# Expert-phase item tables read once per two steps on the scalar, tensor and vector engines, with larger tables and a shifted loop start

A Trainium2 kernel in raw Bass, reviewed for correctness before it was run.

## The reference

~~~python
import numpy as np
import jax
import jax.numpy as jnp
def _softmax(x, axis=-1):
    return jax.nn.softmax(x, axis=axis)
def _gelu(x):
    return jax.nn.gelu(x, approximate=True)
def _silu(x):
    return jax.nn.silu(x)
def _sigmoid(x):
    return jax.nn.sigmoid(x)
def _layernorm(x, axis=-1, eps=1e-05):
    m = jnp.mean(x, axis=axis, keepdims=True)
    v = jnp.var(x, axis=axis, keepdims=True)
    return (x - m) / jnp.sqrt(v + eps)
def _scatter_add(tgt, idx, src, axis=0):
    return tgt.at[idx].add(src)
def _segment_sum(src, seg, n):
    return jax.ops.segment_sum(src, seg, n)
kernel_name = 'mk_seq_postln_d1_jaxref_r8_9c6664'
def setup_inputs(seed: int=0):
    np.random.seed(seed)
    _w = jnp.asarray
    def _L0_attn_setup():
        import jax, jax.numpy as jnp
        import numpy as np
        DIM = 128
        key = jax.random.key(seed)
        kx, kw = jax.random.split(key)
        x = jax.random.normal(kx, (4, 256, DIM), dtype=jnp.float32)
        W_qkv = jax.random.normal(kw, (3 * DIM, DIM), dtype=jnp.float32) * DIM ** (-0.5)
        return {'x': x, 'W_qkv': W_qkv}
    _L0_attn_in = _L0_attn_setup()
    def _L0_ffn_setup():
        import jax, jax.numpy as jnp
        import numpy as np
        E, K, D, H = (8, 2, 128, 256)
        B, S = (1, 128)
        def _grouped_swiglu(x_sorted, counts, w1, w2, w3):
            if hasattr(jax.lax, 'ragged_dot'):
                gs = counts.astype(jnp.int32)
                h = jax.nn.silu(jax.lax.ragged_dot(x_sorted, w1, gs)) * jax.lax.ragged_dot(x_sorted, w3, gs)
                return jax.lax.ragged_dot(h, w2, gs)
            pos = jnp.arange(x_sorted.shape[0])
            eid = jnp.searchsorted(jnp.cumsum(counts), pos, side='right')
            out = jnp.zeros((x_sorted.shape[0], w2.shape[-1]), x_sorted.dtype)
            for e in range(w1.shape[0]):
                xm = jnp.where((eid == e)[:, None], x_sorted, 0.0)
                he = jax.nn.silu(xm @ w1[e]) * (xm @ w3[e])
                out = out + he @ w2[e]
            return out
        key = jax.random.key(seed)
        k0, k1, k2, k3, k4 = jax.random.split(key, 5)
        sD = 1.0 / np.sqrt(D)
        sH = 1.0 / np.sqrt(H)
        return {'hidden_states': jax.random.normal(k0, (B, S, D), jnp.float32), 'gate_w': jax.random.normal(k1, (E, D), jnp.float32) * sD, 'w1': jax.random.normal(k2, (E, D, H), jnp.float32) * sD, 'w2': jax.random.normal(k3, (E, H, D), jnp.float32) * sH, 'w3': jax.random.normal(k4, (E, D, H), jnp.float32) * sD}
    _L0_ffn_in = _L0_ffn_setup()
    _d = {'L0_attn_x': _L0_attn_in['x'], 'L0_attn_W_qkv': _L0_attn_in['W_qkv'], 'L0_ffn_gate_w': _L0_ffn_in['gate_w'], 'L0_ffn_w1': _L0_ffn_in['w1'], 'L0_ffn_w2': _L0_ffn_in['w2'], 'L0_ffn_w3': _L0_ffn_in['w3']}
    _x0 = _d['L0_attn_x']
    _d['L0_attn_x'] = jax.random.normal(jax.random.fold_in(jax.random.key(seed), 1), (32, 256, 128), dtype=_x0.dtype)
    del _x0
    return _d
def reference(L0_attn_x, L0_attn_W_qkv, L0_ffn_gate_w, L0_ffn_w1, L0_ffn_w2, L0_ffn_w3):
    def _L0_attn_ref(x, W_qkv):
        import jax, jax.numpy as jnp
        import numpy as np
        DIM = 128
        qkv = jnp.einsum('bnd,ed->bne', x, W_qkv)
        B, N, _ = qkv.shape
        qkv = qkv.reshape(B, N, 3, DIM).transpose(2, 0, 1, 3)
        q, k, v = (qkv[0], qkv[1], qkv[2])
        scale = DIM ** (-0.5)
        attn = jnp.einsum('bnd,bmd->bnm', q * scale, k)
        attn = jax.nn.softmax(attn, axis=-1)
        out = jnp.einsum('bnm,bmd->bnd', attn, v)
        return out
    def _L0_ffn_ref(hidden_states, gate_w, w1, w2, w3):
        import jax, jax.numpy as jnp
        import numpy as np
        E, K, D, H = (8, 2, 128, 256)
        B, S = (1, 128)
        def _grouped_swiglu(x_sorted, counts, w1, w2, w3):
            if hasattr(jax.lax, 'ragged_dot'):
                gs = counts.astype(jnp.int32)
                h = jax.nn.silu(jax.lax.ragged_dot(x_sorted, w1, gs)) * jax.lax.ragged_dot(x_sorted, w3, gs)
                return jax.lax.ragged_dot(h, w2, gs)
            pos = jnp.arange(x_sorted.shape[0])
            eid = jnp.searchsorted(jnp.cumsum(counts), pos, side='right')
            out = jnp.zeros((x_sorted.shape[0], w2.shape[-1]), x_sorted.dtype)
            for e in range(w1.shape[0]):
                xm = jnp.where((eid == e)[:, None], x_sorted, 0.0)
                he = jax.nn.silu(xm @ w1[e]) * (xm @ w3[e])
                out = out + he @ w2[e]
            return out
        x = hidden_states.reshape(-1, D)
        N = x.shape[0]
        scores = jax.nn.softmax(x @ gate_w.T, axis=-1)
        top_scores, sel = jax.lax.top_k(scores, K)
        sel_flat = sel.T.reshape(-1)
        scores_flat = top_scores.T.reshape(-1)
        order = jnp.argsort(sel_flat, stable=True)
        tok_sorted = order % N
        scores_sorted = scores_flat[order]
        counts = jnp.bincount(sel_flat, length=E)
        x_sorted = x[tok_sorted]
        y = _grouped_swiglu(x_sorted, counts, w1, w2, w3)
        weighted = y * scores_sorted[:, None]
        out = jnp.zeros((N, D), x.dtype).at[tok_sorted].add(weighted)
        return out.reshape(hidden_states.shape)
    x = L0_attn_x
    x = _layernorm(x + _L0_attn_ref(x, L0_attn_W_qkv), axis=-1)
    x = _layernorm(x + _L0_ffn_ref(x, L0_ffn_gate_w, L0_ffn_w1, L0_ffn_w2, L0_ffn_w3), axis=-1)
    return x
_drawn_inputs = setup_inputs
def setup_inputs(seed=0):
    import zlib
    import numpy as np
    out = dict(_drawn_inputs(seed))
    spreads = {}
    factors = {}
    for name, (base, spread) in spreads.items():
        noise = np.random.default_rng([zlib.crc32(name.encode()), seed]).standard_normal(out[name].shape)
        drawn = base * np.exp(spread * noise) if base else spread * noise
        out[name] = jnp.asarray(drawn.astype(out[name].dtype))
    for name, factor in factors.items():
        out[name] = (out[name] * factor).astype(out[name].dtype)
    return out
~~~

## The kernel before

This version passed the check below.

Parts that the change does not touch are left out, as marked.

~~~python
from contextlib import ExitStack
import concourse.bass as bass
from concourse import mybir
F32 = mybir.dt.float32
BF16 = mybir.dt.bfloat16
I32 = mybir.dt.int32
U32 = mybir.dt.uint32
ALU = mybir.AluOpType
ACT = mybir.ActivationFunctionType
X = mybir.AxisListType.X
P = 128
EPS = 1e-5
class At:
    def __init__(self, quarter, offset):
        self.quarter, self.offset = quarter, offset
    def __add__(self, n):
        return At(self.quarter, self.offset + n)
    def __sub__(self, n):
        return At(self.quarter, self.offset - n)
    @property
    def number(self):
        return self.quarter * 4 + self.offset
# ... lines 23 to 31 left out
    def valid(self, count):
        return not isinstance(self.quarter, int) or 0 <= self.number < count
def wait(engine, semaphore, value):
    if not isinstance(value, int) or value > 0:
        engine.wait_ge(semaphore, value)
def steps(engine, first_whole, last_whole, last, step):
    turns = (last_whole + 1 - first_whole) // 4
# ... lines 39 to 43 left out
    for n in range(first_whole + 4 * turns, last + 1):
        step(At(0, n))
def pair_path(experts):
    path, start = [], 1
    for a in range(experts - 1):
        rest = [b for b in range(a + 1, experts) if b != start]
        path += [(a, b) for b in [start] + rest]
        start = path[-1][1] if path[-1][1] > a + 1 else experts - 1
    assert len(set(path)) == experts * (experts - 1) // 2
    assert all(set(p) & set(q) for p, q in zip(path, path[1:]))
    return path
def attention_moe(nc, x, w_qkv, gate_w, w1, w2, w3, out):
    BATCHES, N, D = x.shape
    E, _, H = w1.shape
    C = N // P
    TILES = BATCHES * C
    TOKENS = BATCHES * N
    K = 2
    HC = H // P
    PATH = pair_path(E)
    PAIRS = len(PATH)
    ROW = D + E + 1
    TAG = D + E
    BLOCKS = TOKENS // P
    ITEMS = (K * BLOCKS + PAIRS - 1 + 1) // 2 * 2
    DONE_LAG = PAIRS // 2 + 1
    GROUP = 8
    SCALE = float(D) ** -0.5
    WE = 2 * H
    assert D == P and N == 2 * P and H == 2 * P and BATCHES % 4 == 0 and BLOCKS % 4 == 0 and BLOCKS <= P
    assert K * BLOCKS + PAIRS - 1 <= ITEMS and TILES % GROUP == 0
    assert 2 * DONE_LAG >= K + PAIRS - 1
    x_tiles = x.rearrange("b (c p) d -> b p c d", p=P)
    out_rows = out.rearrange("b n d -> (b n) d")
    rows_dram = nc.dram_tensor("rows", [TOKENS, ROW], F32, kind="Internal").ap()
    row_tiles = rows_dram.rearrange("(b c p) r -> b p c r", p=P, c=C)
    with ExitStack() as ctx:
        def sb(name, shape, dt=F32):
            return ctx.enter_context(nc.sbuf_tensor(name, shape, dt))
        def sem(name):
            return ctx.enter_context(nc.semaphore(name))
# ... lines 85 to 88 left out
        ones = sb("ones", [P, P], BF16)
        expert_i = sb("expert_i", [P, E], I32)
        expert_f = sb("expert_f", [P, E])
        one_i = sb("one_i", [P, E], I32)
        bit_i = sb("bit_i", [P, E], I32)
        bit_f = sb("bit_f", [P, E])
        code_i = sb("code_i", [P, PAIRS], I32)
        code_f = sb("code_f", [P, PAIRS])
        has_i = sb("has_i", [P, E, PAIRS], I32)
        has_f = sb("has_f", [P, E, PAIRS])
        item_i = sb("item_i", [P, ITEMS], I32)
        item_f = sb("item_f", [P, ITEMS])
        slot_i = sb("slot_i", [P, BLOCKS], I32)
        slot_f = sb("slot_f", [P, BLOCKS])
        edge_i = sb("edge_i", [P, 1], I32)
        lane_i = sb("lane_i", [P, 1], I32)
        edge_f = sb("edge_f", [P, 2])
        eps_col = sb("eps_col", [P, C])
# ... lines 107 to 114 left out
        w13 = sb("w13", [P, E, 2, H])
        w2s = sb("w2s", [P, E, WE])
        xin = sb("xin", [P, 4, C, D])
        xT = sb("xT", [P, 2, N])
# ... lines 119 to 127 left out
        rstd = sb("rstd", [P, 2, C])
        x1 = sb("x1", [P, 4, C, ROW])
        x1T = sb("x1T", [P, 2, N])
        top = sb("top", [P, 2, C, 8])
# ... lines 132 to 150 left out
        pos_f = sb("pos_f", [P, TILES])
        pos_i = sb("pos_i", [P, TILES], I32)
        posrow_i = sb("posrow_i", [P, TILES], I32)
        posrow = sb("posrow", [P, TILES])
        posblk_i = sb("posblk_i", [P, TILES], I32)
        posblk = sb("posblk", [P, TILES])
        rowhot = sb("rowhot", [P, 2, GROUP, P], BF16)
        blkhot = sb("blkhot", [P, 2, GROUP, BLOCKS], BF16)
        blktok = sb("blktok", [P, 2, GROUP, 2, BLOCKS], BF16)
        tiles_bf = sb("tiles_bf", [P, TILES], BF16)
        lane_f = sb("lane_f", [P, 1])
        sorted_f = sb("sorted_f", [P, BLOCKS])
        below = sb("below", [BLOCKS, PAIRS])
        inside = sb("inside", [BLOCKS, PAIRS])
        among = sb("among", [BLOCKS, E, PAIRS])
        active = sb("active", [BLOCKS, E])
        scan = sb("scan", [BLOCKS, E], BF16)
        cells = sb("cells", [BLOCKS, E])
        past = sb("past", [BLOCKS, ITEMS, E])
        npast = sb("npast", [BLOCKS, ITEMS], BF16)
        cell_i = sb("cell_i", [1, ITEMS], I32)
        blk_i = sb("blk_i", [1, ITEMS], I32)
        exp_i = sb("exp_i", [1, ITEMS], I32)
        pe_tab = sb("pe_tab", [1, ITEMS + 2, 2], I32)
        ve_tab = sb("ve_tab", [1, ITEMS + 2, 2], I32)
        act_tab = sb("act_tab", [1, ITEMS], I32)
        rows_all = sb("rows_all", [P, BLOCKS + 1, ROW])
        xT_all = sb("xT_all", [P, BLOCKS + 1, P])
        row_in = sb("row_in", [P, 4, ROW])
        w_now = sb("w_now", [P, 2, WE])
        act1 = sb("act1", [P, 2, HC * P])
        gated = sb("gated", [P, 4, HC * P])
        stats2 = sb("stats2", [P, 2, 6])
        mv2 = sb("mv2", [P, 4, 2])
        rstd2 = sb("rstd2", [P, 4, 1])
        res = sb("res", [P, 4, D])
        token = sb("token", [P, 4, 1], U32)
        aim_at = sb("aim_at", [P, 4, 1], U32)
        rows_flat = rows_all[:].rearrange("p b r -> p (b r)")
        xT_flat = xT_all[:].rearrange("p b t -> p (b t)")
        w13_flat = w13[:].rearrange("p e j h -> p (e j h)")
        w2_flat = w2s[:].rearrange("p e c -> p (e c)")
        bank = [ctx.enter_context(nc.psum_tensor(f"bank{i}", [P, 512], F32)) for i in range(8)]
        xT_ps = bank[0][:, 0:N]
        yv_ps = bank[1][:, :]
        s_ps = bank[2][:, :].rearrange("p (c n) -> p c n", c=C)
        pT_ps = bank[3][:, :].rearrange("p (m n) -> p m n", m=C)
        o_ps = bank[4][:, 0:C * D].rearrange("p (c d) -> p c d", c=C)
        x1T_ps = bank[5][:, 0:N]
# ... lines 200 to 259 left out
        blocks_before = sem("blocks_before")
        npast_ready = sem("npast_ready")
        cells_ready = sem("cells_ready")
        aimed = sem("aimed")
        items_known = sem("items_known")
        gathered = sems("gathered", 4)
        turned = sem("turned")
        blkT_kept = sem("blkT_kept")
        w_placed = sem("w_placed")
        h_ready = sem("h_ready")
        act_ready = sem("act_ready")
        gated_ready = sem("gated_ready")
        y_ready = sem("y_ready")
        summed = sem("summed")
        stats2_ready = sem("stats2_ready")
        mv2_ready = sem("mv2_ready")
        rstd2_ready = sem("rstd2_ready")
        res_ready = sem("res_ready")
        stored = sems("stored", 4)
        POOL_CONSTANTS = 12 + PAIRS
        WHOLE = (6, 29)
        LAST = BATCHES - 1 + 5
        STEPS = ITEMS // 2
        WHOLE2 = (DONE_LAG + 2, BLOCKS - 5)
        LAST2 = BLOCKS - 1 + DONE_LAG + 2
        def load_values(engine, registers, table, tops):
            engine.load(registers, table)
            return [nc.s_assert_within(engine.snap(r), 0, top, skip_runtime_bounds_check_because=
                                       "an item's expert is below E, its block at most BLOCKS")
                    for r, top in zip(registers, tops)]
        TOP_EXPERT = (E - 1) * WE
        TOP_BLOCK = BLOCKS * P
        TOP_COLUMN = BLOCKS * ROW
        block = ctx.enter_context(nc.Block())
        @block.sync
        def _(sp):
            sp.dma_start(w_in[:], w_qkv.rearrange("(j e) d -> e j d", e=P)).then_inc(w_loaded, 16)
            sp.dma_start(gate_in[:], gate_w).then_inc(w_loaded, 16)
            def load(b):
                wait(sp, hid_ready, (b - 3).number)
                sp.dma_start(xin[:, b.slot], x_tiles[b.number]).then_inc(x_loaded[b.slot], 16)
            def keep(b):
                sp.wait_ge(scored, (b + 1).number)
                sp.dma_start(row_tiles[b.number], x1[:, b.slot]).then_inc(rows_stored[b.slot], 16)
            def step(i):
                if (i + 2).valid(BATCHES):
                    load(i + 2)
                if (i - 5).valid(BATCHES):
                    keep(i - 5)
                if isinstance(i.quarter, int) and i.number == 2:
                    sp.dma_start(w13[:, :, 0, :], w1.rearrange("e d h -> d e h")).then_inc(e_loaded, 16)
                if isinstance(i.quarter, int) and i.number == 4:
                    sp.dma_start(w13[:, :, 1, :], w3.rearrange("e d h -> d e h")).then_inc(e_loaded, 16)
                if isinstance(i.quarter, int) and i.number == 5:
                    for c in range(HC):
                        sp.dma_start(w2s[:, :, c * D:(c + 1) * D],
# ... lines 316 to 320 left out
        def _(pool):
# ... lines 322 to 330 left out
            pool.iota(expert_i[:], [[1, E]], 0, 0).then_inc(made, 1)
            pool.iota(item_i[:], [[1, ITEMS]], 0, 0).then_inc(made, 1)
            pool.iota(slot_i[:], [[P, BLOCKS]], 0, 1).then_inc(made, 1)
            pool.iota(edge_i[:], [[0, 1]], 0, P).then_inc(made, 1)
# ... lines 335 to 339 left out
            def deviation(b):
                pool.wait_ge(mv_ready, (b + 1).number * C)
                pool.tensor_tensor(var[:, 0:C], mv[:, b.half, :, 1], eps_col[:, 0:C], ALU.add).then_inc(var_ready, 1)
                pool.wait_ge(var_ready, (b + 1).number)
                pool.tensor_tensor(rstd[:, b.half, :], var[:, 0:C], minus_half[:, 0:C], ALU.pow)\
                    .then_inc(rstd_ready, 1)
            def score_rows(b):
                pool.wait_ge(rtotal_ready, (b + 1).number)
                pool.tensor_tensor(chosen[:], onehot[:, b.slot, :, 0, :], onehot[:, b.slot, :, 1, :], ALU.add)\
                    .then_inc(chosen_ready, 1)
                pool.wait_ge(chosen_ready, (b + 1).number)
                pool.tensor_tensor(weight[:], chosen[:], expd[:, b.slot], ALU.mult).then_inc(weight_ready, 1)
                pool.wait_ge(weight_ready, (b + 1).number)
                pool.tensor_tensor(x1[:, b.slot, :, D:D + E], weight[:],
                                   rtotal[:, b.slot, :, None].broadcast_to([P, C, E]), ALU.mult)\
                    .then_inc(scored, 1)
            def see(b):
                pool.wait_ge(pairhot_ready, (b + 1).number)
                at = 2 * b.half
                pool.tensor_tensor(seen[:, at + 1], seen[:, at], pairhot[:, b.slot, 0], ALU.add)\
                    .then_inc(seen_ready, 1)
                pool.wait_ge(seen_ready, b.number * C + 1)
                pool.tensor_tensor(seen[:, (at + 2) % 4], seen[:, at + 1], pairhot[:, b.slot, 1], ALU.add)\
                    .then_inc(seen_ready, 1)
            def keep_pairs(b):
                pool.tensor_tensor(pairhot_all[:, bass.ds(b.number * C, C), :], pairhot[:, b.slot],
                                   pairhot[:, b.slot], ALU.mult).then_inc(pairs_kept, 1)
            def step(i):
                if (i - 2).valid(BATCHES):
# ... lines 369 to 377 left out
            for g in range(TILES // GROUP):
                pool.wait_ge(blkhot_ready, g + 1)
                pool.tensor_tensor(blktok[:, g % 2, :, 0, :], blkhot[:, g % 2],
                                   tiles_bf[:, g * GROUP:(g + 1) * GROUP, None].broadcast_to([P, GROUP, BLOCKS]),
                                   ALU.mult).then_inc(tiles_put, 1)
            for s in range(4):
                pool.wait_ge(rows_stored[s], BATCHES // 4 * 16)
            def gather(n):
                pool.wait_ge(aimed, (n + 1).number)
                pool.sem_inc(pool_turns)
                pool.indirect_dma_start(
                    out=row_in[:, n.slot, :], out_offset=None, in_=rows_dram,
                    in_offset=bass.IndirectOffsetOnAxis(ap=aim_at[:, n.slot, :], axis=0))\
                    .then_inc(gathered[n.slot], 16)
            def deviation2(f):
                pool.wait_ge(mv2_ready, (f + 1).number)
                pool.tensor_tensor(var[:, 0:1], mv2[:, f.slot, 1:2], eps_col[:, 0:1], ALU.add).then_inc(var2_ready, 1)
                pool.wait_ge(var2_ready, (f + 1).number)
                pool.tensor_tensor(rstd2[:, f.slot, :], var[:, 0:1], minus_half[:, 0:1], ALU.pow)\
                    .then_inc(rstd2_ready, 1)
            def scatter_out(f):
                pool.wait_ge(res_ready, (f + 1).number)
                pool.sem_inc(pool_turns)
                pool.indirect_dma_start(
                    out=out_rows, in_=res[:, f.slot, :], in_offset=None,
                    out_offset=bass.IndirectOffsetOnAxis(ap=token[:, f.slot, :], axis=0))\
                    .then_inc(stored[f.slot], 16)
            def step2(m):
                if (m + 4).valid(BLOCKS):
                    gather(m + 4)
                if (m - DONE_LAG - 2).valid(BLOCKS):
                    scatter_out(m - DONE_LAG - 2)
                if (m - DONE_LAG).valid(BLOCKS):
                    deviation2(m - DONE_LAG)
            for n in range(4):
                gather(At(0, n))
            steps(pool, *WHOLE2, LAST2, step2)
            for s in range(4):
                pool.wait_ge(stored[s], BLOCKS // 4 * 16)
        @block.scalar
        def _(act):
# ... lines 419 to 442 left out
            def keep_x1T(b):
                act.wait_ge(x1T_ready, (b + 1).number)
                act.activation(x1T[:, b.half], x1T_ps, ACT.Copy).then_inc(x1T_kept, 1)
                act.activation(x1[:, b.slot, :, TAG], slot_f[:, bass.ds(b.number * C, C)], ACT.Copy)
            def exponent_logits(b):
                act.wait_ge(shifted_ready, (b + 1).number)
# ... lines 449 to 457 left out
                    keep_yv(i)
                if (i - 3).valid(BATCHES):
                    keep_x1T(i - 3)
                if (i - 1).valid(BATCHES):
                    keep_pT(i - 1)
                if (i + 1).valid(BATCHES):
                    keep_xT(i + 1)
            keep_xT(At(0, 0))
            steps(act, *WHOLE, LAST, step)
            act.preload_act_table(ACT.Silu)
            for g in range(TILES // GROUP):
                act.wait_ge(blkhot_ready, g + 1)
                act.activation(blktok[:, g % 2, :, 1, :], blkhot[:, g % 2], ACT.Copy, scale=lane_f[:, 0:1])\
                    .then_inc(lanes_put, 1)
            def keep_block(n):
                act.activation(xT_all[:, bass.ds(n.number, 1), :], blkT_ps[n.half][:, None, 0:P], ACT.Copy)\
                    .then_inc(blkT_kept, 1)
                act.activation(rows_all[:, bass.ds(n.number, 1), :], row_in[:, n.slot, None, :], ACT.Copy)
            def silu(m, k):
                act.wait_ge(h_ready, (m.number * 2) + (k + 1))
                act.activation(act1[:, k], h_ps[k][:, 0:HC * P], ACT.Silu).then_inc(act_ready, 1)
            def place_w(k, expert):
                act.activation(w_now[:, k], w13_flat[:, bass.ds(expert, WE)], ACT.Copy).then_inc(w_placed, 1)
            experts = [act.alloc_register(f"expert{k}") for k in range(2)]
            def step2(m):
                if (m + 1).valid(STEPS):
                    expert = load_values(act, experts, act_tab[0:1, bass.ds((m + 1).number * 2, 2)],
                                         [TOP_EXPERT] * 2)
                for k in range(2):
                    if m.valid(STEPS):
                        silu(m, k)
                    if (m + 1).valid(STEPS):
                        place_w(k, expert[k])
                if (m + 2).valid(BLOCKS):
                    keep_block(m + 2)
            for n in range(2):
                act.wait_ge(turned, n + 1)
                keep_block(At(0, n))
            act.wait_ge(e_loaded, 16 * (2 + HC))
            act.wait_ge(items_known, 1)
            expert = load_values(act, experts, act_tab[0:1, 0:2], [TOP_EXPERT] * 2)
            for k in range(2):
                place_w(k, expert[k])
            steps(act, *WHOLE2, LAST2, step2)
        @block.tensor
        def _(pe):
            pe.wait_ge(w_loaded, 32)
            pe.wait_ge(made, 2)
            pe.matmul(bank[0][:, 0:D], w_in[:, 0, :], w_in[:, 1, :], start=True, stop=True).then_inc(prep_ps, 1)
            pe.transpose(bank[1][:, 0:D], w_in[:, 2, :], ident[:]).then_inc(prep_ps, 1)
            pe.transpose(bank[2][:, 0:E], gate_in[:, :], ident[0:E, 0:E]).then_inc(prep_ps, 1)
            pe.wait_ge(prep_sb, 3)
            pe.wait_ge(made, 5)
            pe.wait_ge(made_v, 1)
            def turn_x(b):
                pe.wait_ge(x_loaded[b.slot], 16 * (b.turn + 1))
                for c in range(C):
                    ins = pe.transpose(xT_ps[:, c * P:(c + 1) * P], xin[:, b.slot, c, :], ident[:])
                ins.then_inc(xT_ready, 1)
            def project(b):
                pe.wait_ge(xT_kept, (b + 1).number)
                pe.matmul(yv_ps[:, 0:N], wqk[:], xT[:, b.half, :], start=True, stop=True)
                for c in range(C):
                    ins = pe.matmul(yv_ps[:, N + c * D:N + (c + 1) * D], xT[:, b.half, c * P:(c + 1) * P],
# ... lines 522 to 598 left out
            pe.wait_ge(scan_ready, 1)
            pe.matmul(bank[0][0:BLOCKS, 0:1], before[0:BLOCKS, 0:BLOCKS], scan[:, E - 1:E],
                      start=True, stop=True).then_inc(blocks_before, 1)
            pe.wait_ge(npast_ready, 1)
            pe.matmul(bank[1][0:1, 0:ITEMS], ones[0:BLOCKS, 0:1], npast[:], start=True, stop=True)\
                .then_inc(cells_ready, 1)
            def turn_block(n):
                pe.wait_ge(gathered[n.slot], 16 * (n.turn + 1))
                pe.transpose(blkT_ps[n.half][:, 0:P], row_in[:, n.slot, 0:D], ident[:]).then_inc(turned, 1)
            def up(m, k, column):
                wait(pe, gated_ready, m.number * 2 + (k - 1))
                pe.wait_ge(w_placed, m.number * 2 + (k + 1))
                for c in range(2 * HC):
                    ins = pe.matmul(h_ps[k][:, c * P:(c + 1) * P],
                                    w_now[:, k, c * P:(c + 1) * P],
                                    xT_flat[:, bass.ds(column, P)], start=True, stop=True)
                ins.then_inc(h_ready, 1)
            def down(m, k, expert):
                at = 2 * m.half + k
                for c in range(HC):
                    ins = pe.matmul(y_ps[at][:, 0:D], gated[:, at, c * P:(c + 1) * P],
                                    w2_flat[:, c * D:][:, bass.ds(expert, D)], start=(c == 0), stop=(c == HC - 1))
                ins.then_inc(y_ready, 1)
            items = [pe.alloc_register(f"item{k}_{what}") for k in range(2) for what in ("expert", "column")]
            def step2(m):
                if m.valid(STEPS + 1):
                    value = load_values(pe, items, pe_tab[:].rearrange("o i j -> o (i j)")[
                        0:1, bass.ds(m.number * 4, 4)], [TOP_EXPERT, TOP_BLOCK] * 2)
                if m.valid(STEPS):
                    pe.wait_ge(blkT_kept, (m + 1).number if (m + 1).valid(BLOCKS + 1) else BLOCKS)
                if (m + 2).valid(BLOCKS):
                    turn_block(m + 2)
                for k in range(2):
                    if m.valid(STEPS):
                        up(m, k, value[2 * k + 1])
                    if (m - 1).valid(STEPS):
                        if not m.valid(STEPS):
                            pe.wait_ge(gated_ready, ITEMS - 1 + k)
                        down(m - 1, k, value[2 * k])
            turn_block(At(0, 0))
            turn_block(At(0, 1))
            pe.wait_ge(items_known, 2)
            steps(pe, *WHOLE2, LAST2, step2)
        @block.vector
        def _(ve):
            ve.memset(seen[:], 0.0).then_inc(made_v, 1)
            ve.memset(zeros[:], 0.0)
            ve.memset(one_i[:], 1)
            ve.memset(rows_all[:, BLOCKS, :], 0.0)
            ve.memset(xT_all[:, BLOCKS, :], 0.0)
            ve.memset(pe_tab[:], 0)
            ve.memset(ve_tab[:], 0).then_inc(made_v, 1)
            ve.wait_ge(made, POOL_CONSTANTS)
            ve.wait_ge(made_v, 2)
            ve.tensor_copy(slot_f[:], slot_i[:]).then_inc(made_v, 1)
            ve.tensor_copy(item_f[:], item_i[:])
            ve.tensor_copy(tiles_bf[:], item_i[:, 0:TILES])
            ve.tensor_copy(lane_f[:], lane_i[:])
            ve.tensor_copy(expert_f[:], expert_i[:])
            ve.tensor_copy(code_f[:], code_i[:])
            ve.tensor_copy(edge_f[:, 0:1], edge_i[:])
            ve.tensor_scalar(edge_f[:, 1:2], edge_i[:], float(P), None, ALU.add)
            ve.tensor_tensor(bit_i[:], one_i[:], expert_i[:], ALU.logical_shift_left)
            ve.tensor_tensor(has_i[:], code_i[:, None, :].broadcast_to([P, E, PAIRS]),
                             expert_i[:, :, None].broadcast_to([P, E, PAIRS]), ALU.logical_shift_right)\
                .then_inc(made_v, 1)
            ve.wait_ge(made_v, 4)
            ve.tensor_scalar(has_i[:], has_i[:], 1, None, ALU.bitwise_and)
            ve.tensor_copy(bit_f[:], bit_i[:]).then_inc(made_v, 1)
            ve.wait_ge(made_v, 5)
            ve.tensor_copy(has_f[:], has_i[:]).then_inc(made_v, 1)
            ve.wait_ge(made_v, 6)
            def row_max(b):
                ve.wait_ge(s_ready, (b + 1).number)
                ve.tensor_reduce(nmax[:, b.half, :], s_ps, X, ALU.max, negate=True).then_inc(nmax_ready, 1)
            def choose_a(b):
                if isinstance(b.quarter, int) and b.number == 0:
                    ve.wait_ge(logit_ready, 1)
                for c in range(C):
# ... lines 678 to 692 left out
            def choose_d(b):
                ve.wait_ge(onehot_ready, (b + 1).number)
                ve.tensor_tensor(bits[:], onehot[:, b.slot], bit_f[:, None, None, :].broadcast_to([P, C, K, E]),
                                 ALU.mult).then_inc(bits_ready, 1)
            def choose_e(b):
                ve.wait_ge(bits_ready, (b + 1).number)
                ve.tensor_reduce(code[:], bits[:].rearrange("p c k e -> p c (k e)"), X, ALU.add)\
                    .then_inc(code_ready, 1)
            def choose_f(b):
# ... lines 702 to 705 left out
            def place_a(b):
                ve.wait_ge(rank_ready, (b + 1).number)
                if (b + 1).valid(BATCHES):
                    ve.wait_ge(logit_ready, (b + 2).number)
                ve.tensor_tensor(picked[:], rank_ps, pairhot[:, b.slot], ALU.mult).then_inc(picked_ready, 1)
            def place_b(b):
                ve.wait_ge(picked_ready, (b + 1).number)
                ve.tensor_reduce(rank_all[:, bass.ds(b.number * C, C)], picked[:], X, ALU.add)\
                    .then_inc(ranked, 1)
            def invert_total(b):
# ... lines 716 to 721 left out
            def residual(b):
# ... lines 723 to 725 left out
                for c in range(C):
                    ins = ve.scalar_tensor_tensor(out=hid[:, b.half, c, :], in0=o_ps[:, c, :],
                                                  scalar=rinv[:, b.half, c:c + 1],
                                                  in1=xin[:, b.slot, c, :], op0=ALU.mult, op1=ALU.add)
                ins.then_inc(hid_ready, 1)
            def statistics(b):
# ... lines 732 to 737 left out
            def normalise(b):
                ve.wait_ge(rstd_ready, (b + 1).number)
                wait(ve, rows_stored[b.slot], b.turn * 16)
                for c in range(C):
                    ins = ve.tensor_scalar(x1[:, b.slot, c, 0:D], hid[:, b.half, c, :],
                                           mv[:, b.half, c, 0:1], rstd[:, b.half, c:c + 1],
                                           ALU.subtract, ALU.mult)
                ins.then_inc(x1_ready, 1)
            def step(i):
# ... lines 747 to 779 left out
            made_steps = [0]
            def tabled(ins):
                made_steps[0] += 1
                ins.then_inc(table, 1)
                ve.wait_ge(table, made_steps[0])
            ve.wait_ge(count_ready, 1)
            tabled(ve.tensor_copy(count[:], bank[6][:, 0:PAIRS]))
            tabled(ve.tensor_tensor_scan(upto[:], count[:], zeros[:], 0.0, ALU.add, ALU.add))
            tabled(ve.tensor_tensor(start[:], upto[:], count[:], ALU.subtract))
            ve.wait_ge(pairs_kept, BATCHES)
            ve.wait_ge(ranked, BATCHES)
            tabled(ve.tensor_tensor(started[:], pairhot_all[:], start[:, None, :].broadcast_to([P, TILES, PAIRS]),
                                    ALU.mult))
            tabled(ve.tensor_reduce(pos_f[:], started[:], X, ALU.add))
            tabled(ve.tensor_tensor(pos_i[:], pos_f[:], rank_all[:], ALU.add))
            ve.tensor_scalar(posblk_i[:], pos_i[:], P.bit_length() - 1, None, ALU.logical_shift_right)
            tabled(ve.tensor_scalar(posrow_i[:], pos_i[:], P - 1, None, ALU.bitwise_and))
            ve.tensor_copy(posblk[:], posblk_i[:])
            tabled(ve.tensor_copy(posrow[:], posrow_i[:]))
            for g in range(TILES // GROUP):
                wait(ve, group_done, g - 1)
# ... lines 801 to 806 left out
            ve.wait_ge(group_done, TILES // GROUP)
            tabled(ve.tensor_copy(sorted_f[:], bank[2][:, BLOCKS:2 * BLOCKS]))
            tabled(ve.scalar_tensor_tensor(out=sorted_f[:], in0=bank[2][:, 0:BLOCKS], scalar=float(P),
                                           in1=sorted_f[:], op0=ALU.mult, op1=ALU.add))
            def aim(n):
                ve.tensor_scalar(aim_at[:, n.slot, :], sorted_f[:, bass.ds(n.number, 1)], 1.0, None, ALU.mult)\
                    .then_inc(aimed, 1)
            for n in range(4):
                aim(At(0, n))
            tabled(ve.tensor_scalar(below[:], start[0:BLOCKS], edge_f[0:BLOCKS, 1:2], None, ALU.is_lt))
            tabled(ve.scalar_tensor_tensor(out=inside[:], in0=upto[0:BLOCKS], scalar=edge_f[0:BLOCKS, 0:1],
                                           in1=below[:], op0=ALU.is_gt, op1=ALU.mult))
            tabled(ve.tensor_tensor(among[:], has_f[0:BLOCKS], inside[:, None, :].broadcast_to([BLOCKS, E, PAIRS]),
                                    ALU.mult))
            tabled(ve.tensor_reduce(active[:], among[:], X, ALU.max))
            ve.tensor_tensor_scan(scan[:], active[:], zeros[0:BLOCKS, 0:E], 0.0, ALU.add, ALU.add)\
                .then_inc(scan_ready, 1)
            ve.wait_ge(scan_ready, 1)
            ve.wait_ge(blocks_before, 1)
            tabled(ve.tensor_tensor(cells[:], scan[:], bank[0][0:BLOCKS, 0:1].broadcast_to([BLOCKS, E]), ALU.add))
            tabled(ve.tensor_tensor(past[:], cells[:, None, :].broadcast_to([BLOCKS, ITEMS, E]),
                                    item_f[0:BLOCKS, :, None].broadcast_to([BLOCKS, ITEMS, E]), ALU.is_le))
            with nc.allow_low_precision(reason="counts up to 8"):
                ve.tensor_reduce(npast[:], past[:], X, ALU.add).then_inc(npast_ready, 1)
            ve.wait_ge(cells_ready, 1)
            tabled(ve.tensor_copy(cell_i[:], bank[1][0:1, 0:ITEMS]))
            ve.tensor_scalar(act_tab[:], cell_i[:], E - 1, WE.bit_length() - 1,
                             ALU.bitwise_and, ALU.logical_shift_left).then_inc(items_known, 1)
            ve.tensor_scalar(exp_i[:], cell_i[:], E - 1, None, ALU.bitwise_and)
            tabled(ve.tensor_scalar(blk_i[:], cell_i[:], E.bit_length() - 1, None, ALU.logical_shift_right))
            ve.tensor_copy(pe_tab[:, 2:, 0], act_tab[:])
            ve.tensor_scalar(pe_tab[:, 0:ITEMS, 1], blk_i[:], float(P), None, ALU.mult).then_inc(items_known, 1)
            tabled(ve.tensor_scalar(ve_tab[:, 2:, 0], blk_i[:], float(ROW), None, ALU.mult))
            tabled(ve.scalar_tensor_tensor(out=ve_tab[:, 2:, 1], in0=exp_i[:], scalar=float(D),
                                           in1=ve_tab[:, 2:, 0], op0=ALU.add, op1=ALU.add))
            def multiply(m, k):
                ve.wait_ge(act_ready, m.number * 2 + (k + 1))
                ve.tensor_tensor(gated[:, 2 * m.half + k], act1[:, k], h_ps[k][:, HC * P:2 * HC * P], ALU.mult)\
                    .then_inc(gated_ready, 1)
            def add_up(m, k, column, score):
                ve.wait_ge(y_ready, m.number * 2 + (k + 1))
                wait(ve, summed, m.number * 2 + k)
                rows = rows_flat[:, bass.ds(column, D)]
                ve.scalar_tensor_tensor(out=rows, in0=y_ps[2 * m.half + k][:, 0:D],
                                        scalar=rows_flat[:, bass.ds(score, 1)], in1=rows,
                                        op0=ALU.mult, op1=ALU.add).then_inc(summed, 1)
            def statistics2(f):
                if f.valid(BLOCKS) and isinstance(f.quarter, int) and f.number + DONE_LAG > STEPS:
                    ve.wait_ge(summed, ITEMS)
                else:
                    ve.wait_ge(summed, (f + DONE_LAG).number * 2)
                ve.bn_stats(stats2[:, f.half, :], rows_all[:, bass.ds(f.number, 1), 0:D].rearrange("p o d -> p (o d)"))\
                    .then_inc(stats2_ready, 1)
            def finish(f):
                ve.wait_ge(rstd2_ready, (f + 1).number)
                wait(ve, stored[f.slot], f.turn * 16)
                ve.tensor_scalar(token[:, f.slot, :], rows_flat[:, bass.ds(f.number * ROW + TAG, 1)], 1.0, None,
                                 ALU.mult)
                ve.tensor_scalar(res[:, f.slot, :], rows_flat[:, bass.ds(f.number * ROW, D)],
                                 mv2[:, f.slot, 0:1], rstd2[:, f.slot, :], ALU.subtract, ALU.mult)\
                    .then_inc(res_ready, 1)
            def aggregate2(f):
                ve.bn_aggr(mv2[:, f.slot, :], stats2[:, f.half, :]).then_inc(mv2_ready, 1)
            items = [ve.alloc_register(f"item{k}_{what}") for k in range(2) for what in ("column", "score")]
            def step2(m):
                if (m - 1).valid(STEPS):
                    value = load_values(ve, items, ve_tab[:].rearrange("o i j -> o (i j)")[
                        0:1, bass.ds(m.number * 4, 4)], [TOP_COLUMN, TOP_COLUMN + ROW - 1] * 2)
                for k in range(2):
                    if m.valid(STEPS):
                        multiply(m, k)
                    if k == 0 and (m + 4).valid(BLOCKS):
                        aim(m + 4)
                    if (m - 1).valid(STEPS):
                        add_up(m - 1, k, value[2 * k], value[2 * k + 1])
                if (m - DONE_LAG).valid(BLOCKS):
                    statistics2(m - DONE_LAG)
                    ve.wait_ge(stats2_ready, (m - DONE_LAG + 1).number)
                if (m - DONE_LAG - 1).valid(BLOCKS):
                    finish(m - DONE_LAG - 1)
                if (m - DONE_LAG).valid(BLOCKS):
                    aggregate2(m - DONE_LAG)
            steps(ve, *WHOLE2, LAST2, step2)
_INS = ["L0_attn_x", "L0_attn_W_qkv", "L0_ffn_gate_w", "L0_ffn_w1", "L0_ffn_w2", "L0_ffn_w3"]
def kernel(**inputs):
    import numpy as _np
    import concourse.bacc as _bacc
    from concourse import mybir as _mybir
    from concourse.bass_utils import run_bass_kernel_spmd as _run
    nc = _bacc.Bacc("TRN2", target_bir_lowering=False, num_devices=1)
    arrays, args = {}, []
    for name in _INS:
        a = _np.ascontiguousarray(inputs[name])
        arrays[f"in_{name}_dram"] = a
        args.append(nc.dram_tensor(f"in_{name}_dram", a.shape, _mybir.dt.from_np(a.dtype), kind="ExternalInput").ap())
    shape = inputs["L0_attn_x"].shape
    args.append(nc.dram_tensor("out_0_dram", shape, _mybir.dt.float32, kind="ExternalOutput").ap())
    attention_moe(nc, *args)
# ... lines 905 to 907 left out
~~~

## The change

The expert phase read its item tables (expert, block column, score offset) into registers on every step. This version reads twice as many entries at once, on every second step, so that each register load is paid half as often on ACT, PE and VE. The tables gain two padding items so that the last wide read stays inside them. The rolled loop now starts on an even step, and PE waits for transposed blocks once per two steps.

~~~diff
--- before.py
+++ after.py
@@ -170,11 +170,11 @@
         npast = sb("npast", [BLOCKS, ITEMS], BF16)
         cell_i = sb("cell_i", [1, ITEMS], I32)
         blk_i = sb("blk_i", [1, ITEMS], I32)
         exp_i = sb("exp_i", [1, ITEMS], I32)
-        pe_tab = sb("pe_tab", [1, ITEMS + 2, 2], I32)
-        ve_tab = sb("ve_tab", [1, ITEMS + 2, 2], I32)
-        act_tab = sb("act_tab", [1, ITEMS], I32)
+        pe_tab = sb("pe_tab", [1, ITEMS + 4, 2], I32)
+        ve_tab = sb("ve_tab", [1, ITEMS + 4, 2], I32)
+        act_tab = sb("act_tab", [1, ITEMS + 2], I32)
         rows_all = sb("rows_all", [P, BLOCKS + 1, ROW])
         xT_all = sb("xT_all", [P, BLOCKS + 1, P])
         row_in = sb("row_in", [P, 4, ROW])
         w_now = sb("w_now", [P, 2, WE])
@@ -279,9 +279,10 @@
         POOL_CONSTANTS = 12 + PAIRS
         WHOLE = (6, 29)
         LAST = BATCHES - 1 + 5
         STEPS = ITEMS // 2
-        WHOLE2 = (DONE_LAG + 2, BLOCKS - 5)
+        WHOLE2 = (DONE_LAG + 3, BLOCKS - 5)
+        assert WHOLE2[0] % 2 == 0
         LAST2 = BLOCKS - 1 + DONE_LAG + 2
         def load_values(engine, registers, table, tops):
             engine.load(registers, table)
             return [nc.s_assert_within(engine.snap(r), 0, top, skip_runtime_bounds_check_because=
@@ -477,26 +478,27 @@
                 act.wait_ge(h_ready, (m.number * 2) + (k + 1))
                 act.activation(act1[:, k], h_ps[k][:, 0:HC * P], ACT.Silu).then_inc(act_ready, 1)
             def place_w(k, expert):
                 act.activation(w_now[:, k], w13_flat[:, bass.ds(expert, WE)], ACT.Copy).then_inc(w_placed, 1)
-            experts = [act.alloc_register(f"expert{k}") for k in range(2)]
+            experts = [act.alloc_register(f"expert{k}") for k in range(4)]
+            expert = []
             def step2(m):
-                if (m + 1).valid(STEPS):
-                    expert = load_values(act, experts, act_tab[0:1, bass.ds((m + 1).number * 2, 2)],
-                                         [TOP_EXPERT] * 2)
+                if m.half == 1 and (m + 1).valid(STEPS):
+                    expert[:] = load_values(act, experts, act_tab[0:1, bass.ds((m + 1).number * 2, 4)],
+                                            [TOP_EXPERT] * 4)
                 for k in range(2):
                     if m.valid(STEPS):
                         silu(m, k)
                     if (m + 1).valid(STEPS):
-                        place_w(k, expert[k])
+                        place_w(k, expert[(m + 1).half * 2 + k])
                 if (m + 2).valid(BLOCKS):
                     keep_block(m + 2)
             for n in range(2):
                 act.wait_ge(turned, n + 1)
                 keep_block(At(0, n))
             act.wait_ge(e_loaded, 16 * (2 + HC))
             act.wait_ge(items_known, 1)
-            expert = load_values(act, experts, act_tab[0:1, 0:2], [TOP_EXPERT] * 2)
+            expert[:] = load_values(act, experts, act_tab[0:1, 0:4], [TOP_EXPERT] * 4)
             for k in range(2):
                 place_w(k, expert[k])
             steps(act, *WHOLE2, LAST2, step2)
         @block.tensor
@@ -618,24 +620,25 @@
                 for c in range(HC):
                     ins = pe.matmul(y_ps[at][:, 0:D], gated[:, at, c * P:(c + 1) * P],
                                     w2_flat[:, c * D:][:, bass.ds(expert, D)], start=(c == 0), stop=(c == HC - 1))
                 ins.then_inc(y_ready, 1)
-            items = [pe.alloc_register(f"item{k}_{what}") for k in range(2) for what in ("expert", "column")]
+            items = [pe.alloc_register(f"item{k}_{what}") for k in range(4) for what in ("expert", "column")]
+            value = []
             def step2(m):
-                if m.valid(STEPS + 1):
-                    value = load_values(pe, items, pe_tab[:].rearrange("o i j -> o (i j)")[
-                        0:1, bass.ds(m.number * 4, 4)], [TOP_EXPERT, TOP_BLOCK] * 2)
-                if m.valid(STEPS):
-                    pe.wait_ge(blkT_kept, (m + 1).number if (m + 1).valid(BLOCKS + 1) else BLOCKS)
+                if m.half == 0 and m.valid(STEPS + 1):
+                    value[:] = load_values(pe, items, pe_tab[:].rearrange("o i j -> o (i j)")[
+                        0:1, bass.ds(m.number * 4, 8)], [TOP_EXPERT, TOP_BLOCK] * 4)
+                if m.half == 0 and m.valid(STEPS):
+                    pe.wait_ge(blkT_kept, (m + 2).number if (m + 2).valid(BLOCKS + 1) else BLOCKS)
                 if (m + 2).valid(BLOCKS):
                     turn_block(m + 2)
                 for k in range(2):
                     if m.valid(STEPS):
-                        up(m, k, value[2 * k + 1])
+                        up(m, k, value[4 * m.half + 2 * k + 1])
                     if (m - 1).valid(STEPS):
                         if not m.valid(STEPS):
                             pe.wait_ge(gated_ready, ITEMS - 1 + k)
-                        down(m - 1, k, value[2 * k])
+                        down(m - 1, k, value[4 * m.half + 2 * k])
             turn_block(At(0, 0))
             turn_block(At(0, 1))
             pe.wait_ge(items_known, 2)
             steps(pe, *WHOLE2, LAST2, step2)
@@ -646,8 +649,9 @@
             ve.memset(one_i[:], 1)
             ve.memset(rows_all[:, BLOCKS, :], 0.0)
             ve.memset(xT_all[:, BLOCKS, :], 0.0)
             ve.memset(pe_tab[:], 0)
+            ve.memset(act_tab[:], 0)
             ve.memset(ve_tab[:], 0).then_inc(made_v, 1)
             ve.wait_ge(made, POOL_CONSTANTS)
             ve.wait_ge(made_v, 2)
             ve.tensor_copy(slot_f[:], slot_i[:]).then_inc(made_v, 1)
@@ -829,17 +833,17 @@
             with nc.allow_low_precision(reason="counts up to 8"):
                 ve.tensor_reduce(npast[:], past[:], X, ALU.add).then_inc(npast_ready, 1)
             ve.wait_ge(cells_ready, 1)
             tabled(ve.tensor_copy(cell_i[:], bank[1][0:1, 0:ITEMS]))
-            ve.tensor_scalar(act_tab[:], cell_i[:], E - 1, WE.bit_length() - 1,
+            ve.tensor_scalar(act_tab[:, 0:ITEMS], cell_i[:], E - 1, WE.bit_length() - 1,
                              ALU.bitwise_and, ALU.logical_shift_left).then_inc(items_known, 1)
             ve.tensor_scalar(exp_i[:], cell_i[:], E - 1, None, ALU.bitwise_and)
             tabled(ve.tensor_scalar(blk_i[:], cell_i[:], E.bit_length() - 1, None, ALU.logical_shift_right))
-            ve.tensor_copy(pe_tab[:, 2:, 0], act_tab[:])
+            ve.tensor_copy(pe_tab[:, 2:ITEMS + 2, 0], act_tab[:, 0:ITEMS])
             ve.tensor_scalar(pe_tab[:, 0:ITEMS, 1], blk_i[:], float(P), None, ALU.mult).then_inc(items_known, 1)
-            tabled(ve.tensor_scalar(ve_tab[:, 2:, 0], blk_i[:], float(ROW), None, ALU.mult))
-            tabled(ve.scalar_tensor_tensor(out=ve_tab[:, 2:, 1], in0=exp_i[:], scalar=float(D),
-                                           in1=ve_tab[:, 2:, 0], op0=ALU.add, op1=ALU.add))
+            tabled(ve.tensor_scalar(ve_tab[:, 2:ITEMS + 2, 0], blk_i[:], float(ROW), None, ALU.mult))
+            tabled(ve.scalar_tensor_tensor(out=ve_tab[:, 2:ITEMS + 2, 1], in0=exp_i[:], scalar=float(D),
+                                           in1=ve_tab[:, 2:ITEMS + 2, 0], op0=ALU.add, op1=ALU.add))
             def multiply(m, k):
                 ve.wait_ge(act_ready, m.number * 2 + (k + 1))
                 ve.tensor_tensor(gated[:, 2 * m.half + k], act1[:, k], h_ps[k][:, HC * P:2 * HC * P], ALU.mult)\
                     .then_inc(gated_ready, 1)
@@ -866,20 +870,21 @@
                                  mv2[:, f.slot, 0:1], rstd2[:, f.slot, :], ALU.subtract, ALU.mult)\
                     .then_inc(res_ready, 1)
             def aggregate2(f):
                 ve.bn_aggr(mv2[:, f.slot, :], stats2[:, f.half, :]).then_inc(mv2_ready, 1)
-            items = [ve.alloc_register(f"item{k}_{what}") for k in range(2) for what in ("column", "score")]
+            items = [ve.alloc_register(f"item{k}_{what}") for k in range(4) for what in ("column", "score")]
+            value = []
             def step2(m):
-                if (m - 1).valid(STEPS):
-                    value = load_values(ve, items, ve_tab[:].rearrange("o i j -> o (i j)")[
-                        0:1, bass.ds(m.number * 4, 4)], [TOP_COLUMN, TOP_COLUMN + ROW - 1] * 2)
+                if m.half == 0 and m.valid(STEPS + 1):
+                    value[:] = load_values(ve, items, ve_tab[:].rearrange("o i j -> o (i j)")[
+                        0:1, bass.ds(m.number * 4, 8)], [TOP_COLUMN, TOP_COLUMN + ROW - 1] * 4)
                 for k in range(2):
                     if m.valid(STEPS):
                         multiply(m, k)
                     if k == 0 and (m + 4).valid(BLOCKS):
                         aim(m + 4)
                     if (m - 1).valid(STEPS):
-                        add_up(m - 1, k, value[2 * k], value[2 * k + 1])
+                        add_up(m - 1, k, value[4 * m.half + 2 * k], value[4 * m.half + 2 * k + 1])
                 if (m - DONE_LAG).valid(BLOCKS):
                     statistics2(m - DONE_LAG)
                     ve.wait_ge(stats2_ready, (m - DONE_LAG + 1).number)
                 if (m - DONE_LAG - 1).valid(BLOCKS):
~~~

## The check

The check is the build for the chip, then a run in the instruction-level simulator with its race detector on. The run must end, and the outputs must be finite and agree with the reference within bounds. The ways it can end:

A. it passes
B. a data race: two accesses to the same memory (SBUF, PSUM or DRAM) that nothing orders, a PSUM bank conflict among them
C. a semaphore race: a wait that different increments can meet, or an increment or clear that is not ordered with a wait and can change what the wait sees
D. deadlock or hang: instructions wait on each other for ever, whether the build finds the cycle, the simulator stops, or the run times out
E. NaN or inf turns up in an output or on the way
F. wrong values: finite, but they differ from the reference by more than the check allows
G. a read of memory that was never written or still holds another tile's data, or an access out of bounds
H. the build refuses the kernel: no space, an operand or instruction that the hardware rules do not allow, or a check of the builder such as low-precision accumulation
I. the chip stops the program with an error

## The review, before the run

Sizes: BLOCKS=64, PAIRS=28, ITEMS=156, STEPS=78, DONE_LAG=15. `WHOLE2` becomes (18, 59). `steps` then makes 10 trips of four steps, covering 18..57, with 0..17 unrolled before and 58..80 after. Every shift is valid inside the loop: m-17 >= 1 and m+4 <= 61.

**Table bounds.** PE and VE load 8 words at `m.number * 4` for even m up to 78, so words 312..319 of (156+4)*2=320. ACT's last load is at m=75, entries 152..155 of 158. All fit.

**Table contents.** Rows 0 and 1 (in `pe_tab` the expert column only) and rows 158 and 159 are zero from the memsets. The slices `2:ITEMS + 2` and `act_tab[:, 0:ITEMS]` have matching lengths. The extra `ve.memset(act_tab[:], 0)` precedes the `made_v` increment that VE waits for. ACT reads only after `items_known`, so there is no unwritten read and no race.

**PE and VE indices.** `4 * m.half + 2 * k` selects row 2m+k for both parities. The load is at even m and the uses are at m and m+1. With the body starting at 18, each load precedes its uses within one trip. The tail starts at 58, which also reloads first.

**The thinned blkT_kept wait.** At even m, PE waits for m+2, which means `keep_block(m+1)` has run. That covers `turn_block(m+2)` (needs m+1) and `turn_block(m+3)` on the next step (needs m+2). Each block has at least two experts, so step m only uses blocks up to m and `up` is covered too.

There is no cycle. `keep_block(m+1)` ends ACT step m-1, which needs only `up(m-1, k)`, already issued by PE. At m=0 the two prologue keeps supply 2. At m=62 the wait is 64, supplied by ACT step 61, and from m=64 it stays at BLOCKS.

**Other buffers.** Waits on `gated_ready`, `w_placed`, `act_ready`, `y_ready` and `summed` are unchanged, as is reuse of `w_now`, `act1`, `gated` and `row_in`.

**Least trusted: ACT's `expert` list.** ACT loads at odd m for steps m+1 and m+2, through `if m.half == 1 and (m + 1).valid(STEPS)`. It uses `expert[(m + 1).half * 2 + k]`. Odd m uses entries 0 and 1 just loaded. Even m uses entries 2 and 3 loaded on the previous step.

The rolled body is traced as 18, 19, 20, 21. Its first step is even and uses entries 2 and 3 before any load in the body. At trace time these list entries are the values made at unrolled m=17, words 38 and 39, which are the experts of step 19.

`load_values` returns `engine.snap(r)`, a value fixed when it is taken. The load at m=21 rewrites the registers and makes new values, but the traced instruction at the top of the body still names the old ones.

- Trip 0, m=18: places weights for step 19 with step 19's experts, correct.
- Trip 1, m=22: places weights for step 23, again with step 19's experts.
- Trips 2 to 9: the same for steps 27, 31, ..., 55.

That makes nine steps, 18 items, whose `w_now` can hold another expert's w1 and w3. PE's `down` and VE's `add_up` use the right expert and score, so the product mixes experts. The affected blocks receive finite but wrong contributions before the final layernorm. About 292 tokens per pair means 2 to 3 blocks per pair, so experts do change between step 19 and steps 23..55.

`assert WHOLE2[0] % 2 == 0` protects PE and VE, whose loads are on even steps. ACT would need an odd start. The fault disappears only if a snapped value re-reads its source register in place.

**Remaining doubts.** One load into eight registers, and more live registers, might meet a builder limit. No line shown settles that. Nothing here creates NaN: wrong offsets still stay at or below `TOP_EXPERT`.

Chances: A 17%, B 2%, C 1%, D 2%, E 1%, F 68%, G 2%, H 6%, I 1%.

Forecast: F

## The result

The version gave wrong values.

~~~text
output 0 (32, 256, 128): relative error 1.046e-01 (under 2e-2 is asked for); farthest at (20, 70, 118): 0.897784411907196 for -1.5782628059387207
~~~

## The repair

A later version passed the same check. Against the failing version:

~~~diff
--- before.py
+++ after.py
@@ -258,19 +258,18 @@
         group_done = sem("group_done")
         scan_ready = sem("scan_ready")
         blocks_before = sem("blocks_before")
         npast_ready = sem("npast_ready")
         cells_ready = sem("cells_ready")
         aimed = sem("aimed")
         items_known = sem("items_known")
         gathered = sems("gathered", 4)
         turned = sem("turned")
-        blkT_kept = sem("blkT_kept")
         w_placed = sem("w_placed")
         h_ready = sem("h_ready")
         act_ready = sem("act_ready")
         gated_ready = sem("gated_ready")
         y_ready = sem("y_ready")
         summed = sem("summed")
         stats2_ready = sem("stats2_ready")
         mv2_ready = sem("mv2_ready")
         rstd2_ready = sem("rstd2_ready")
@@ -465,37 +464,36 @@
                     keep_xT(i + 1)
             keep_xT(At(0, 0))
             steps(act, *WHOLE, LAST, step)
             act.preload_act_table(ACT.Silu)
             for g in range(TILES // GROUP):
                 act.wait_ge(blkhot_ready, g + 1)
                 act.activation(blktok[:, g % 2, :, 1, :], blkhot[:, g % 2], ACT.Copy, scale=lane_f[:, 0:1])\
                     .then_inc(lanes_put, 1)
             def keep_block(n):
-                act.activation(xT_all[:, bass.ds(n.number, 1), :], blkT_ps[n.half][:, None, 0:P], ACT.Copy)\
-                    .then_inc(blkT_kept, 1)
+                act.activation(xT_all[:, bass.ds(n.number, 1), :], blkT_ps[n.half][:, None, 0:P], ACT.Copy)
                 act.activation(rows_all[:, bass.ds(n.number, 1), :], row_in[:, n.slot, None, :], ACT.Copy)
             def silu(m, k):
                 act.wait_ge(h_ready, (m.number * 2) + (k + 1))
                 act.activation(act1[:, k], h_ps[k][:, 0:HC * P], ACT.Silu).then_inc(act_ready, 1)
             def place_w(k, expert):
                 act.activation(w_now[:, k], w13_flat[:, bass.ds(expert, WE)], ACT.Copy).then_inc(w_placed, 1)
             experts = [act.alloc_register(f"expert{k}") for k in range(4)]
             expert = []
             def step2(m):
-                if m.half == 1 and (m + 1).valid(STEPS):
+                if m.half == 0 and (m + 1).valid(STEPS):
                     expert[:] = load_values(act, experts, act_tab[0:1, bass.ds((m + 1).number * 2, 4)],
                                             [TOP_EXPERT] * 4)
                 for k in range(2):
                     if m.valid(STEPS):
                         silu(m, k)
                     if (m + 1).valid(STEPS):
-                        place_w(k, expert[(m + 1).half * 2 + k])
+                        place_w(k, expert[m.half * 2 + k])
                 if (m + 2).valid(BLOCKS):
                     keep_block(m + 2)
             for n in range(2):
                 act.wait_ge(turned, n + 1)
                 keep_block(At(0, n))
             act.wait_ge(e_loaded, 16 * (2 + HC))
             act.wait_ge(items_known, 1)
             expert[:] = load_values(act, experts, act_tab[0:1, 0:4], [TOP_EXPERT] * 4)
             for k in range(2):
@@ -621,25 +619,23 @@
                     ins = pe.matmul(y_ps[at][:, 0:D], gated[:, at, c * P:(c + 1) * P],
                                     w2_flat[:, c * D:][:, bass.ds(expert, D)], start=(c == 0), stop=(c == HC - 1))
                 ins.then_inc(y_ready, 1)
             items = [pe.alloc_register(f"item{k}_{what}") for k in range(4) for what in ("expert", "column")]
             value = []
             def step2(m):
                 if m.half == 0 and m.valid(STEPS + 1):
                     value[:] = load_values(pe, items, pe_tab[:].rearrange("o i j -> o (i j)")[
                         0:1, bass.ds(m.number * 4, 8)], [TOP_EXPERT, TOP_BLOCK] * 4)
-                if m.half == 0 and m.valid(STEPS):
-                    pe.wait_ge(blkT_kept, (m + 2).number if (m + 2).valid(BLOCKS + 1) else BLOCKS)
-                if (m + 2).valid(BLOCKS):
-                    turn_block(m + 2)
                 for k in range(2):
                     if m.valid(STEPS):
                         up(m, k, value[4 * m.half + 2 * k + 1])
+                    if k == 0 and (m + 2).valid(BLOCKS):
+                        turn_block(m + 2)
                     if (m - 1).valid(STEPS):
                         if not m.valid(STEPS):
                             pe.wait_ge(gated_ready, ITEMS - 1 + k)
                         down(m - 1, k, value[4 * m.half + 2 * k])
             turn_block(At(0, 0))
             turn_block(At(0, 1))
             pe.wait_ge(items_known, 2)
             steps(pe, *WHOLE2, LAST2, step2)
         @block.vector
~~~

## Which parts matter

Each of these was run through the same check:

- the repair without its part at lines 267 to 267 (from `blkT_kept = sem("blkT_kept")`) of the failing version: passed the check
- only the part of the repair at lines 474 to 475 (from `act.activation(xT_all[:, bass.ds(n.number, 1), :], blkT_ps[n.half][:, `) of the failing version: deadlocked ("DeadlockException: Deadlock detected! / simulate(): machine quiescent with 11 timeline(s) still parked — deadlock: /   core 0 I-1199: parked on SemWait { wait: SyncWait { sync_type: semaphore, id: 173, ant_name: Some("h_ready"), wait_mode: sem_ge_imm, wait_value: Some(1), wait_reg: None }, receive_overhead_ns: 8 }")
- only the part of the repair at lines 492 to 492 (from `place_w(k, expert[(m + 1).half * 2 + k])`) of the failing version: gave wrong values ("output 0 (32, 256, 128): relative error 2.324e-01 (under 2e-2 is asked for); farthest at (25, 255, 34): -0.26805222034454346 for 2.2216596603393555")
- only the part of the repair at lines 630 to 633 (from `if m.half == 0 and m.valid(STEPS):`) of the failing version: failed with a data race ("RaceCondition: Single-core race (core 0) / READ(row_in) without proper synchronization with prior op WRITE(row_in) that updates gathered2 to 16, but this READ only waited on gathered2 >= 0. The prior op is SDMA packets on SWDGE queue 0 (qPoolDynamic) engines 0,1,2,3,4,5,6,7,8,9,10,11,12,13,14,15 (#2 on engine 0). / Prior Instruction I-500 :  PL DMACopy out=[dt.float32@row_in_set+274:[[548, 128], [1, 137]]] in=[dt.float32@rows_set:[[137, 8192], [1, 137]], dt.uint32@aim_at_set+2:[[4, 128], [1, 1]], R[Pool_last_index_498]] queue=qPoolDynamic mode=Copy oob_i")
- the repair without its part at lines 485 to 485 (from `if m.half == 1 and (m + 1).valid(STEPS):`) of the failing version: gave wrong values ("output 0 (32, 256, 128): relative error 2.324e-01 (under 2e-2 is asked for); farthest at (25, 255, 34): -0.26805222034454346 for 2.2216596603393555")
- the repair without its part at lines 637 to 637 (from `if (m - 1).valid(STEPS):`) of the failing version: failed with a data race ("RaceCondition: Single-core race (core 0) / READ(row_in) without proper synchronization with prior op WRITE(row_in) that updates gathered2 to 16, but this READ only waited on gathered2 >= 0. The prior op is SDMA packets on SWDGE queue 0 (qPoolDynamic) engines 0,1,2,3,4,5,6,7,8,9,10,11,12,13,14,15 (#2 on engine 0). / Prior Instruction I-500 :  PL DMACopy out=[dt.float32@row_in_set+274:[[548, 128], [1, 137]]] in=[dt.float32@rows_set:[[137, 8192], [1, 137]], dt.uint32@aim_at_set+2:[[4, 128], [1, 1]], R[Pool_last_index_498]] queue=qPoolDynamic mode=Copy oob_i")

## Why

The fault is in ACT's `step2`. The load is taken at odd steps, `if m.half == 1 and (m + 1).valid(STEPS):`, and its result is kept in the list `expert` across steps. The use is `place_w(k, expert[(m + 1).half * 2 + k])`. An odd step uses entries 0 and 1, just loaded. An even step uses entries 2 and 3, loaded on the step before.

In unrolled code this is correct. `WHOLE2 = (DONE_LAG + 3, BLOCKS - 5)` is (18, 59), since BLOCKS is 64, PAIRS 28 and DONE_LAG 15. `turns` is (59 + 1 - 18) // 4 = 10, so the loop covers steps 18 to 57 and its body is traced once for four steps, the first of them even.

That first step runs before any load in the body. While that step is traced, `expert` still holds the values snapped at unrolled step 17, whose load starts at entry 18 * 2 = 36. Entries 2 and 3 are therefore items 38 and 39, the experts of step 19.

The body's own later loads make new values through `engine.snap(r)`. The instructions already traced at the top of the body do not name them. Python's list is updated at trace time; no value is carried over the back edge.

Trip 0 is right by coincidence: step 18 places weights for step 19. Trips 1 to 9 run steps 22, 26, ..., 54 and place the weights of steps 23, 27, ..., 55 with an old expert number. That is nine steps, 18 of 156 items. `down` and `add_up` use the right expert and score, so finite products with wrong w1 and w3 enter the rows. This agrees with a relative error of 1.046e-01.

Two lines of the repair remove it, as a pair. `if m.half == 0 and (m + 1).valid(STEPS):` puts a load at the first step of the body. `place_w(k, expert[m.half * 2 + k])` then takes entries 0 and 1 on the loading step and 2 and 3 on the next. Every value is now made and used within one trip. The last load, at m = 76, reads entries 154 to 157 of the 158 in `act_tab`. This is a cure.

The runs show that the new index does not serve without the load condition. That the load condition does not serve without the new index is read from the code: even steps would take the experts of step m + 2 and odd steps those of step m. The repair without the load condition gave wrong values. The new index alone gave wrong values too, with the same 2.324e-01. There, even steps take the experts of step m (the body's first step an old value again) and odd steps those of step m + 2 where m + 1 is wanted, so nearly every step is shifted and the error is larger.

The rest of the repair drops `blkT_kept` and moves `turn_block`. It is unrelated to the fault. The two runs with 2.324e-01 differ in exactly these lines and report the same error at the same place.

The runs that split it:
- With the increment removed but the wait kept, PE at step 0 waits for `blkT_kept` ahead of `up`. ACT's first `silu` is parked on `h_ready` at 1, which only that `up` raises.
- With the early `turn_block` removed and none put back, nothing waits for the gather of block 2 or any later block before `row_in` is read, hence the race on `gathered2`.
- Leaving the unused `sem("blkT_kept")` in place passed.

The two ACT lines alone, with `blkT_kept` kept, are the smallest repair the evidence supports; not run. Dropping only the index line from the repair was not run either. No run shows which expert number the stale value held on each trip; that it was step 19's is read from the code.

## On a chip

By the code, it would do the same harm on a chip: the traced instructions address `w13_flat` with an old expert number, so the weights of nine steps are wrong wherever the expert has changed, and nothing in the code raises an error. The simulator's values were wrong in themselves; this was not an objection of the race detector. No chip run is shown.

## The review in hindsight

The review named the cause and the letter. The step that decided it was writing out one trip as "18, 19, 20, 21" and asking which traced value the first step's `expert[2]` and `expert[3]` name: "Its first step is even and uses entries 2 and 3 before any load in the body." It then counted the trips, found trip 0 correct and trips 1 to 9 using step 19's experts, and checked that experts change between step 19 and steps 23 to 55.

It also saw that `assert WHOLE2[0] % 2 == 0` suits PE and VE, which load on even steps, and not ACT, which loads on odd ones. The repair moved ACT's load to even steps, in line with that reading. It closed the thinned `blkT_kept` wait as safe, and the runs give no sign against that.

It rested on a snapped value being fixed when taken and said what would follow if it were not. No real flaw shows.

## What to carry to other kernels

When a per-step load becomes a load every second step, trace one trip of the rolled body for each engine by itself. Every value that should change from trip to trip must be made earlier in the same trip, because a Python variable carried out of unrolled code names the same old value on every trip. A parity assert on the loop start covers only the engines whose load falls on that parity. A first trip that comes out right proves nothing about the later ones, since the value from the unrolled part can fit it exactly.
